# A change to a kernel

A Trainium2 kernel in Tile for eight cores. Each change is traced through the code before it is run; then its result is given, and at the end why.

## The inputs

From the reference program:

~~~python
kernel_name = 'mk_flamingo_gated_d2_seqx_r8_3b3645'
~~~

The reference program's inputs, by name, type and shape, before any split over the cores:

~~~text
x: bfloat16 [16, 100, 128]
ctx_1024: bfloat16 [16, 1444, 128]
g_xattn: bfloat16 [2]
g_ffn: bfloat16 [2]
L0_xattn_ln_m_w: bfloat16 [128]
L0_xattn_ln_m_b: bfloat16 [128]
L0_xattn_ln_l_w: bfloat16 [128]
L0_xattn_ln_l_b: bfloat16 [128]
L0_xattn_Wq: bfloat16 [128, 512]
L0_xattn_Wkv: bfloat16 [128, 1024]
L0_xattn_Wout: bfloat16 [512, 128]
L0_ffn_weight: bfloat16 [128, 128]
L0_ffn_aux_weight1: bfloat16 [128, 128]
L0_ffn_aux_weight2: bfloat16 [128, 128]
L0_ffn_bias: bfloat16 [128]
L1_xattn_Wq: bfloat16 [1024, 128]
L1_xattn_Wk: bfloat16 [1024, 128]
L1_xattn_Wv: bfloat16 [1024, 128]
L1_xattn_Wo: bfloat16 [128, 1024]
L1_xattn_bo: bfloat16 [128]
L1_ffn_W_in: bfloat16 [128, 128]
L1_ffn_in_norm_w: bfloat16 [128]
L1_ffn_Wr: bfloat16 [8, 128]
L1_ffn_expert_bias: bfloat16 [8]
L1_ffn_Wg: bfloat16 [8, 512, 128]
L1_ffn_Wu: bfloat16 [8, 512, 128]
L1_ffn_Wd: bfloat16 [8, 128, 512]
L1_ffn_enorm_w: bfloat16 [8, 128]
L1_ffn_out_norm_w: bfloat16 [128]
L1_ffn_W_out: bfloat16 [128, 128]
~~~

## The kernel

This version passes the check below.

~~~python
from concourse import mybir
F32 = mybir.dt.float32
BF = mybir.dt.bfloat16
AF = mybir.ActivationFunctionType
ALU = mybir.AluOpType
AX = mybir.AxisListType
NB = 2
NT = 100
D = 128
NK = 1444
MAIN = 1408
TAIL = NK - MAIN
NE = 8
FF = 512
EPS = 1e-5
REPS = 1.1920928955078125e-07
CORES = ("core_a", "core_b", "hbm")
def input_shard_spec():
    return {"x": (CORES, None, None), "ctx_1024": (CORES, None, None)}
def kernel(tc, ins, outs):
    nc = tc.nc
    with (
        tc.sbuf_pool(name="const", bufs=1) as cp,
        tc.sbuf_pool(name="work", bufs=2) as wk,
        tc.sbuf_pool(name="probs", bufs=6) as pp,
        tc.psum_pool(name="ps_s", bufs=2) as ps_s,
        tc.psum_pool(name="ps_o", bufs=2) as ps_o,
        tc.psum_pool(name="ps_m", bufs=2) as ps_m,
        nc.allow_low_precision(reason="bf16 matmul operands"),
    ):
        Kernel(tc, ins, outs[0], cp, wk, pp, ps_s, ps_o, ps_m).run()
class Fillers:
    def __init__(self):
        self.q = []
    def add(self, *gens):
        self.q.extend(gens)
    def advance(self, n):
        while n > 0 and self.q:
            try:
                next(self.q[0])
                n -= 1
            except StopIteration:
                self.q.pop(0)
    def drain(self):
        self.advance(10**9)
class Kernel:
    def __init__(self, tc, ins, out, cp, wk, pp, ps_s, ps_o, ps_m):
        self.tc, self.nc, self.ins, self.out = tc, tc.nc, ins, out
        self.cp, self.wk, self.pp = cp, wk, pp
        self.ps_s, self.ps_o, self.ps_m = ps_s, ps_o, ps_m
        self.fill = Fillers()
    def m(self, shape, name, dtype=F32):
        return self.ps_m.tile(shape, dtype, tag="m", name=name)
    def s2(self, name):
        return self.ps_s.tile([128, 2, 512], F32, tag="s", name=name)
    def raw_col(self, name, eng):
        raw = self.cp.tile([128, 1], BF, name=name + "_raw")
        eng.dma_start(out=raw[:], in_=self.ins[name].rearrange("(d o) -> d o", o=1))
        return raw
    def row(self, name, n, eng):
        t = self.cp.tile([128, n], BF, name=name + "_r")
        src = self.ins[name]
        src = src[:, :].flatten() if len(src.shape) > 1 else src[:]
        eng.dma_start(out=t[:], in_=src.partition_broadcast(128))
        return t
    def cvt(self, r, name):
        t = self.cp.tile([128, 1], F32, name=name)
        self.nc.vector.tensor_copy(out=t[:], in_=r[:])
        return t
    def load_ctx(self, b, eng, a, c):
        ctx = self.ins["ctx_1024"]
        if a < 11:
            eng.dma_start(
                out=self.ctx[b][:, a:c, :], in_=ctx[b, 0:MAIN, :].rearrange("(p j) d -> p j d", j=11)[:, a:c, :]
            )
        else:
            eng.dma_start(out=self.ctx[b][0:TAIL, 11, :], in_=ctx[b, MAIN:NK, :])
    def load_w1(self, n, eng):
        t = self.cp.tile([128, 8, D], BF, name="w1" + n)
        eng.dma_start(out=t[:], in_=self.ins["L1_xattn_" + n].rearrange("(k p) d -> p k d", p=128))
        self.w1[n] = t
    def startup(self):
        from concourse.masks import make_identity
        nc, cp, ins = self.nc, self.cp, self.ins
        sp, act, dve = nc.sync, nc.scalar, nc.vector
        names = {"wl": "L0_xattn_ln_l_w", "bl": "L0_xattn_ln_l_b", "wm": "L0_xattn_ln_m_w", "bm": "L0_xattn_ln_m_b"}
        self.idf = cp.tile([128, 128], F32, name="idf")
        make_identity(nc, self.idf[:])
        self.mhalf = cp.tile([128, 16], F32, name="mhalf")
        dve.memset(self.mhalf[:], -0.5)
        self.ctx = [cp.tile([128, 12, D], BF, name=f"ctx{b}") for b in range(NB)]
        self.ctxT = [cp.tile([128, 12, D], BF, name=f"ctxT{b}") for b in range(NB)]
        for b in range(NB):
            dve.memset(self.ctx[b][:, 11, :], 0.0)
        self.qTm = cp.tile([128, NB, 2, 4, NT], BF, name="qTm")
        for i in range(2):
            nc.gpsimd.memset(self.qTm[64 - 64 * i : 128 - 64 * i, :, i, :, :], 0.0)
        self.x100 = cp.tile([NT, NB, D], BF, name="x100")
        sp.dma_start(out=self.x100[:], in_=ins["x"].rearrange("b t d -> t b d"))
        self.load_ctx(0, act, 0, 4)
        self.wkv0 = cp.tile([128, 1024], BF, name="wkv0")
        sp.dma_start(out=self.wkv0[:], in_=ins["L0_xattn_Wkv"][:, :])
        raw = {"wm": self.raw_col(names["wm"], act)}
        self.wq0 = cp.tile([128, 512], BF, name="wq0")
        sp.dma_start(out=self.wq0[:], in_=ins["L0_xattn_Wq"][:, :])
        raw["wl"] = self.raw_col(names["wl"], act)
        raw["bl"] = self.raw_col(names["bl"], sp)
        self.load_ctx(0, act, 4, 11)
        self.load_ctx(0, sp, 11, 12)
        self.wm_r = self.row(names["wm"], D, sp)
        self.bm_r = self.row(names["bm"], D, sp)
        raw["bm"] = self.raw_col(names["bm"], sp)
        self.wl_r = self.row(names["wl"], D, sp)
        self.bl_r = self.row(names["bl"], D, sp)
        self.load_ctx(1, sp, 0, 11)
        self.load_ctx(1, sp, 11, 12)
        self.w1 = {}
        self.load_w1("Wq", sp)
        self.load_w1("Wk", sp)
        self.gx = self.row("g_xattn", 2, sp)
        self.gf = self.row("g_ffn", 2, sp)
        self.mvl = cp.tile([NT, NB, 2], F32, name="mv_lat")
        self.r2 = cp.tile([NT, NB], F32, name="r2")
        self.z = cp.tile([NT, NB, D], BF, name="zlat")
        self.lq = cp.tile([128, NB, NT], BF, name="lq")
        self.lk = cp.tile([128, NB, NT], BF, name="lk")
        self.kT = cp.tile([128, NB, 4, NT], BF, name="kT")
        self.qw = cp.tile([128, NB, 8, NT], BF, name="qw")
        self.lat = cp.tile([NT, NB, D], BF, name="lat")
        self.lat_stats(0)
        self.idb = cp.tile([128, 128], BF, name="idb")
        dve.tensor_copy(out=self.idb[:], in_=self.idf[:])
        self.ctx_stats(0, 0)
        self.ctx_transpose(0, 0, act.copy)
        self.wm_c = self.cvt(raw["wm"], "wm_c")
        wc = cp.tile([128, 128], BF, name="wc")
        dve.tensor_scalar(out=wc[:], in0=self.idf[:], scalar1=-1.0 / 128, scalar2=self.wm_c[:], op0=ALU.add, op1=ALU.mult)
        self.wkT = cp.tile([128, 4, D], BF, name="wkT")
        t = self.m([128, 4, D], "wkT_ps")
        for k in range(4):
            nc.tensor.matmul(t[:, k, :], lhsT=self.wkv0[:, k * 128 : (k + 1) * 128], rhs=wc[:], start=True, stop=True)
        act.copy(out=self.wkT[:], in_=t[:])
        self.lat_z(0)
        self.wl_c = self.cvt(raw["wl"], "wl_c")
        self.bl_c = self.cvt(raw["bl"], "bl_c")
        for _ in self.lat_q(0):
            pass
        self.ctx_values(0, 0, dve)
        self.ctx_transpose(0, 4, act.copy)
        self.ctx_stats(0, 4)
        self.bm_c = self.cvt(raw["bm"], "bm_c")
        self.bd = cp.tile([128, 1], F32, name="bd")
        dve.tensor_tensor(out=self.bd[:], in0=self.bl_c[:], in1=self.bm_c[:], op=ALU.subtract)
    def late_loads(self):
        nc, cp, ins = self.nc, self.cp, self.ins
        sp = nc.sync
        self.wout0 = cp.tile([128, 4, D], BF, name="wout0")
        sp.dma_start(out=self.wout0[:], in_=ins["L0_xattn_Wout"].rearrange("(k p) d -> p k d", p=128))
        self.f0 = []
        for i, n in enumerate(("L0_ffn_weight", "L0_ffn_aux_weight1", "L0_ffn_aux_weight2")):
            t = cp.tile([128, D], BF, name=f"f0_{i}")
            sp.dma_start(out=t[:], in_=ins[n][:, :])
            self.f0.append(t)
        self.fb0 = cp.tile([128, D], BF, name="fb0")
        nc.gpsimd.memset(self.fb0[:], 0.0)
        sp.dma_start(out=self.fb0[0:1, :], in_=ins["L0_ffn_bias"].rearrange("(o d) -> o d", o=1))
        bo_raw = self.raw_col("L1_xattn_bo", sp)
        self.load_w1("Wv", sp)
        self.woT1 = cp.tile([128, 8, D], BF, name="woT1")
        sp.dma_start_transpose(out=self.woT1[:], in_=ins["L1_xattn_Wo"][:, :])
        inw_raw = self.raw_col("L1_ffn_in_norm_w", sp)
        onw_raw = self.raw_col("L1_ffn_out_norm_w", sp)
        self.win = cp.tile([128, D], BF, name="win")
        sp.dma_start(out=self.win[:], in_=ins["L1_ffn_W_in"][:, :])
        self.wr = cp.tile([128, D], BF, name="wr")
        nc.gpsimd.memset(self.wr[:], 0.0)
        sp.dma_start(out=self.wr[0:NE, :], in_=ins["L1_ffn_Wr"][:, :])
        self.eb_r = self.row("L1_ffn_expert_bias", NE, sp)
        self.enw_r = self.row("L1_ffn_enorm_w", NE * D, sp)
        self.woutT = cp.tile([128, 1, D], BF, name="woutT")
        sp.dma_start_transpose(out=self.woutT[:], in_=ins["L1_ffn_W_out"][:, :])
        self.wgT = cp.tile([128, 1, NE * FF], BF, name="wgT")
        sp.dma_start_transpose(out=self.wgT[:], in_=ins["L1_ffn_Wg"].rearrange("e f d -> (e f) d"))
        self.wuT = cp.tile([128, 1, NE * FF], BF, name="wuT")
        sp.dma_start_transpose(out=self.wuT[:], in_=ins["L1_ffn_Wu"].rearrange("e f d -> (e f) d"))
        self.wdT = cp.tile([128, 4, NE * D], BF, name="wdT")
        sp.dma_start_transpose(out=self.wdT[:], in_=ins["L1_ffn_Wd"].rearrange("e d f -> (e d) f"))
        self.late_raw = dict(bo=bo_raw, inw=inw_raw, onw=onw_raw)
    def late_consts(self):
        nc, cp = self.nc, self.cp
        self.ones = cp.tile([128, 128], BF, name="ones")
        nc.gpsimd.memset(self.ones[:], 1.0)
        self.sel = cp.tile([128, 256], BF, name="sel")
        nc.gpsimd.memset(self.sel[:], 0.0)
        nc.gpsimd.memset(self.sel[:, 127:128], 1.0)
        self.erow = cp.tile([128, 16, 128], BF, name="erow")
        nc.gpsimd.tensor_copy(out=self.erow[:], in_=self.idf[:, 0:16].unsqueeze(2).to_broadcast([128, 16, 128]))
        self.rd = [cp.tile([128, NT], BF, name=f"rd{i}") for i in range(2)]
        self.nrd = 0
        for t in self.rd:
            nc.gpsimd.memset(t[:], 0.0)
        self.tgx = cp.tile([128, 2], F32, name="tgx")
        nc.scalar.activation(out=self.tgx[:], in_=self.gx[:], func=AF.Tanh)
        self.tgf = cp.tile([128, 2], F32, name="tgf")
        nc.scalar.activation(out=self.tgf[:], in_=self.gf[:], func=AF.Tanh)
    def moe_bufs(self):
        cp = self.cp
        self.oT1, self.x3T, self.hTb, self.hTf, self.actb, self.ow, self.sq = ([] for _ in range(7))
        for b in range(NB):
            for lst, name, shape, dt in (
                (self.oT1, "oT1", [128, 16, NT], BF), (self.x3T, "x3T", [128, NT], F32),
                (self.hTb, "hTb", [128, NT], BF), (self.hTf, "hTf", [128, NT], F32),
                (self.actb, "actb", [128, NE, 4, NT], BF), (self.ow, "ow", [128, NT], BF),
                (self.sq, "sq", [128, NT], BF),
            ):
                lst.append(cp.tile(shape, dt, name=f"{name}_{b}"))
    def rsqrt(self, dst, src, eps, scale=None):
        nc = self.nc
        p, n = src.shape[0], src.shape[1]
        if scale is None:
            nc.vector.tensor_scalar(out=dst, in0=src, scalar1=eps, scalar2=None, op0=ALU.add)
        else:
            nc.vector.tensor_scalar(out=dst, in0=src, scalar1=scale, scalar2=eps, op0=ALU.mult, op1=ALU.add)
        self.pow(dst)
    def pow(self, t):
        p, n = t.shape[0], t.shape[1]
        self.nc.gpsimd.tensor_tensor(out=t, in0=t, in1=self.mhalf[0:p, 0:n], op=ALU.pow)
    def stats(self, x, mv, tag):
        nc, wk = self.nc, self.wk
        st = wk.tile([128, 6], F32, name="st_" + tag, tag="st")
        p = x.shape[0]
        nc.vector.bn_stats(out=st[0:p, :], in_=x)
        nc.vector.bn_aggr(out=mv, in_=st[0:p, :])
    def norm_T(self, x, name):
        nc, wk = self.nc, self.wk
        mv = wk.tile([NT, 2], F32, name="mv_" + name, tag="mv")
        rs = wk.tile([NT, 1], F32, name="rs_" + name, tag="rs")
        self.stats(x, mv[:], name)
        self.rsqrt(rs[:], mv[:, 1:2], EPS)
        yield
        xn = wk.tile([NT, D], BF, name="xn", tag="xn")
        nc.vector.tensor_scalar(out=xn[:], in0=x, scalar1=mv[:, 0:1], scalar2=rs[:], op0=ALU.subtract, op1=ALU.mult)
        yield
        t = self.m([128, NT], "xT_ps", BF)
        nc.tensor.transpose(t[:], xn[:], self.idb[0:NT, 0:NT])
        xT = wk.tile([128, NT], BF, name="xT", tag="xT")
        nc.vector.tensor_copy(out=xT[:], in_=t[:])
        yield
        self.nT = xT
    def lat_stats(self, b):
        self.stats(self.x100[:, b, :], self.mvl[:, b, :], f"lat{b}")
        self.rsqrt(self.r2[:, b : b + 1], self.mvl[:, b, 1:2], EPS * EPS, scale=1.0 + EPS)
    def lat_z(self, b):
        self.nc.vector.tensor_scalar(
            out=self.z[:, b, :], in0=self.x100[:, b, :], scalar1=self.mvl[:, b, 0:1], scalar2=self.r2[:, b : b + 1],
            op0=ALU.subtract, op1=ALU.mult,
        )
    def lat_q(self, b):
        nc = self.nc
        zT = self.m([128, NT], "zT", BF)
        nc.tensor.transpose(zT[:], self.z[:, b, :], self.idb[0:NT, 0:NT])
        self.zT = zT
        nc.vector.tensor_scalar(
            out=self.lq[:, b, :], in0=zT[:], scalar1=self.wl_c[:], scalar2=self.bl_c[:], op0=ALU.mult, op1=ALU.add
        )
        yield
        t = self.m([128, 4, NT], "qT_ps")
        for k in range(4):
            nc.tensor.matmul(t[:, k, :], lhsT=self.wq0[:, k * 128 : (k + 1) * 128], rhs=self.lq[:, b, :], start=True, stop=True)
        nc.scalar.mul(out=self.qTm[0:64, b, 0, :, :], in_=t[0:64, :, :], mul=0.125)
        nc.vector.tensor_scalar(out=self.qTm[64:128, b, 1, :, :], in0=t[64:128, :, :], scalar1=0.125, scalar2=None, op0=ALU.mult)
        yield
        for i in range(2):
            t = self.m([128, 4, NT], "qw_ps")
            for k in range(4):
                nc.tensor.matmul(t[:, k, :], lhsT=self.wkT[:, k, :], rhs=self.qTm[:, b, i, k, :], start=True, stop=True)
            eng = (nc.scalar.copy, nc.vector.tensor_copy)[i]
            eng(out=self.qw[:, b, 4 * i : 4 * i + 4, :], in_=t[:])
            yield
    def lat_kv(self, b):
        nc = self.nc
        zT = self.m([128, NT], "zT", BF)
        nc.tensor.transpose(zT[:], self.z[:, b, :], self.idb[0:NT, 0:NT])
        nc.vector.tensor_scalar(
            out=self.lk[:, b, :], in0=zT[:], scalar1=self.wl_c[:], scalar2=self.bd[:], op0=ALU.mult, op1=ALU.add
        )
        yield
        t = self.m([128, 4, NT], "kT_ps")
        for k in range(4):
            nc.tensor.matmul(t[:, k, :], lhsT=self.wkv0[:, k * 128 : (k + 1) * 128], rhs=self.lk[:, b, :], start=True, stop=True)
        nc.vector.tensor_copy(out=self.kT[:, b, :, :], in_=t[:])
        yield
        nc.vector.tensor_tensor(out=self.lat[:, b, :], in0=self.z[:, b, :], in1=self.wl_r[0:NT, :], op=ALU.mult)
        nc.vector.tensor_tensor(out=self.lat[:, b, :], in0=self.lat[:, b, :], in1=self.bl_r[0:NT, :], op=ALU.add)
        yield
    def lat_b1(self):
        self.lat_stats(1)
        yield
        self.lat_z(1)
        yield
        yield from self.lat_q(1)
        yield from self.lat_kv(1)
    def ctx_transpose(self, b, j0, evac):
        nc = self.nc
        t = self.m([128, 4, 128], "cT_ps", BF)
        for j in range(j0, j0 + 4):
            nc.tensor.transpose(t[:, j - j0, :], self.ctx[b][:, j, :], self.idb[:])
        evac(out=self.ctxT[b][:, j0 : j0 + 4, :], in_=t[:])
    def ctx_stats(self, b, j0):
        cp = self.cp
        if not hasattr(self, "rstd"):
            self.rstd, self.vz, self.cmv = {}, {}, {}
        if b not in self.rstd:
            self.cmv[b] = cp.tile([128, 12, 2], F32, name=f"cmv{b}")
            self.rstd[b] = cp.tile([128, 12], F32, name=f"crs{b}")
            self.vz[b] = cp.tile([128, 12, D], BF, name=f"vz{b}")
        mv, rs = self.cmv[b], self.rstd[b]
        for j in range(j0, j0 + 4):
            self.stats(self.ctx[b][:, j, :], mv[:, j, :], f"c{b}")
        self.rsqrt(rs[:, j0 : j0 + 4], mv[:, j0 : j0 + 4, 1], EPS)
    def ctx_values(self, b, j0, eng):
        nc = self.nc
        mv, rs, v = self.cmv[b], self.rstd[b], self.vz[b]
        for j in range(j0, j0 + 4):
            nc.vector.tensor_scalar(
                out=v[:, j, :], in0=self.ctx[b][:, j, :], scalar1=mv[:, j, 0:1], scalar2=rs[:, j : j + 1],
                op0=ALU.subtract, op1=ALU.mult,
            )
        w = self.wm_r[:].unsqueeze(1).to_broadcast([128, 4, D])
        eng.tensor_tensor(out=v[:, j0 : j0 + 4, :], in0=v[:, j0 : j0 + 4, :], in1=w, op=ALU.mult)
        spans = [(j0, j0 + 4, 128)] if j0 < 8 else [(8, 11, 128), (11, 12, TAIL)]
        for a, c, p in spans:
            bb = self.bm_r[0:p, :].unsqueeze(1).to_broadcast([p, c - a, D])
            eng.tensor_tensor(out=v[0:p, a:c, :], in0=v[0:p, a:c, :], in1=bb, op=ALU.add)
    def ctx_gen(self, b, groups, eng):
        for j0 in groups:
            self.ctx_transpose(b, j0, self.nc.vector.tensor_copy)
            self.ctx_stats(b, j0)
            yield
            self.ctx_values(b, j0, eng)
            yield
    def ctx_values_gen(self, b, j0):
        self.ctx_values(b, j0, self.nc.vector)
        yield
    def prep_w0(self):
        nc, cp = self.nc, self.cp
        wvT = cp.tile([128, 4, D], BF, name="wvT")
        t = self.m([128, 4, D], "wvT_ps", BF)
        for k in range(4):
            nc.tensor.transpose(t[:, k, :], self.wkv0[:, 512 + k * 128 : 512 + (k + 1) * 128], self.idb[:])
        nc.vector.tensor_copy(out=wvT[:], in_=t[:])
        yield
        self.n0 = cp.tile([128, 8, D], BF, name="n0")
        for i in range(2):
            t = self.m([128, 4, D], "n0_ps")
            for k in range(4):
                sl = slice(64 * i, 64 * i + 64)
                nc.tensor.matmul(t[:, k, :], lhsT=wvT[sl, k, :], rhs=self.wout0[sl, k, :], start=True, stop=True)
            nc.vector.tensor_copy(out=self.n0[:, 4 * i : 4 * i + 4, :], in_=t[:])
            yield
        wT = cp.tile([128, 2, D], BF, name="ffT")
        t = self.m([128, 2, D], "ffT_ps", BF)
        nc.tensor.transpose(t[:, 0, :], self.f0[0][:], self.idb[:])
        nc.tensor.transpose(t[:, 1, :], self.f0[1][:], self.idb[:])
        nc.vector.tensor_copy(out=wT[:], in_=t[:])
        yield
        t = self.m([128, D], "a12_ps")
        nc.tensor.matmul(t[:], lhsT=wT[:, 1, :], rhs=self.f0[2][:], start=True, stop=True)
        a12 = cp.tile([128, D], BF, name="a12")
        nc.vector.tensor_copy(out=a12[:], in_=t[:])
        yield
        t = self.m([128, D], "wc0_ps")
        nc.tensor.matmul(t[:], lhsT=wT[:, 0, :], rhs=a12[:], start=True, stop=True)
        self.wc0 = cp.tile([128, D], BF, name="wc0")
        nc.vector.tensor_copy(out=self.wc0[:], in_=t[:])
        yield
    def heads1(self, dst, wa, wb, scale, name):
        nc = self.nc
        for i in range(2):
            sl = slice(64 * i, 64 * i + 64)
            for k0 in (0, 4):
                t = self.m([128, 4, D], name)
                for k in range(k0, k0 + 4):
                    nc.tensor.matmul(t[:, k - k0, :], lhsT=wa[sl, k, :], rhs=wb[sl, k, :], start=True, stop=True)
                o = dst[:, i * 8 + k0 : i * 8 + k0 + 4, :]
                if k0:
                    nc.scalar.mul(out=o, in_=t[:], mul=scale)
                else:
                    nc.vector.tensor_scalar(out=o, in0=t[:], scalar1=scale, scalar2=None, op0=ALU.mult)
                yield
    def prep_m1(self):
        self.m1 = self.cp.tile([128, 16, D], BF, name="m1")
        yield from self.heads1(self.m1, self.w1["Wq"], self.w1["Wk"], 0.125, "m1_ps")
        nc, cp = self.nc, self.cp
        self.bo_c = cp.tile([128, 1], F32, name="bo_c")
        nc.vector.tensor_scalar(out=self.bo_c[:], in0=self.late_raw["bo"][:], scalar1=self.tgx[:, 1:2], scalar2=None, op0=ALU.mult)
        yield
    def prep_n1(self):
        nc, cp = self.nc, self.cp
        self.n1 = cp.tile([128, 16, D], BF, name="n1")
        yield from self.heads1(self.n1, self.w1["Wv"], self.woT1, 1.0, "n1_ps")
        cen = cp.tile([128, D], BF, name="cen")
        nc.vector.tensor_scalar(out=cen[:], in0=self.idf[:], scalar1=-1.0 / 128, scalar2=None, op0=ALU.add)
        t = self.m([128, D], "winT_ps", BF)
        nc.tensor.transpose(t[:], self.win[:], self.idb[:])
        wiT = cp.tile([128, D], F32, name="wiT")
        nc.vector.tensor_copy(out=wiT[:], in_=t[:])
        cenf = cp.tile([128, D], F32, name="cenf")
        nc.vector.tensor_scalar(out=cenf[:], in0=self.idf[:], scalar1=-1.0 / 128, scalar2=None, op0=ALU.add)
        yield
        t = self.m([128, D], "cwin_ps")
        nc.tensor.matmul(t[:], lhsT=cenf[:], rhs=wiT[:], start=True, stop=True)
        self.cwin = cp.tile([128, D], F32, name="cwin")
        nc.vector.tensor_copy(out=self.cwin[:], in_=t[:])
        yield
        t = self.m([128, 128], "wrT_ps", BF)
        nc.tensor.transpose(t[:], self.wr[:], self.idb[:])
        self.wrT = cp.tile([128, NE], F32, name="wrT")
        nc.vector.tensor_copy(out=self.wrT[:], in_=t[:, 0:NE])
        self.inw_c = self.cvt(self.late_raw["inw"], "inw_c")
        self.onw_c = self.cvt(self.late_raw["onw"], "onw_c")
        yield
    def attend(self, steps, H, nq, oT):
        nc, wk, pp = self.nc, self.wk, self.pp
        hc = H // 2
        n = hc * nq
        ops = [self.ps_o.tile([128, n], F32, tag="o", name="o") for c in range(2)]
        accs = [
            wk.tile([128, 2, n], BF, name="accv", tag="accv"),
            wk.tile([128, 2, n], BF, name="accg", tag="accg"),
        ]
        last = len(steps) - 1
        pool_steps = {1, 4, 7, 10}
        groups = [[i for i in range(len(steps)) if i not in pool_steps], sorted(pool_steps)]
        P = {}
        def add(i):
            g = int(i in pool_steps)
            lst, acc, eng = groups[g], accs[g], (nc.vector, nc.gpsimd)[g]
            k = lst.index(i)
            r = steps[i]["rows"]
            if k == 1:
                eng.tensor_tensor(out=acc[:], in0=P[lst[0]][:], in1=P[i][:], op=ALU.add)
            elif k > 1:
                eng.tensor_tensor(out=acc[0:r], in0=acc[0:r], in1=P[i][0:r], op=ALU.add)
        def pv(i):
            st = steps[i]
            kr = st["v"].shape[0]
            for c in range(2):
                nc.tensor.matmul(ops[c][:], lhsT=st["v"], rhs=P[i][0:kr, c, :], start=(i == 0), stop=(i == last))
            add(i)
        for i, st in enumerate(steps):
            P[i] = pp.tile([128, 2, n], BF, name="P", tag="P")
            s = self.s2("s")
            m = st["out"]
            for c in range(2):
                st["score"](s[0:m, c, 0:n], c)
            kw = {} if st["scale"] is None else {"scale": st["scale"]}
            nc.scalar.activation(out=P[i][0:m, :, :], in_=s[0:m, :, 0:n], func=AF.Exp, **kw)
            if i > 0:
                pv(i - 1)
            yield
        pv(last)
        osb = wk.tile([128, 2, n], BF, name="osb", tag="osb")
        nc.scalar.copy(out=osb[:, 0, :], in_=ops[0][:])
        nc.vector.tensor_copy(out=osb[:, 1, :], in_=ops[1][:])
        def finish():
            dps = self.m([128, nq], "den")
            for g in range(2):
                for h in range(H):
                    nc.tensor.matmul(
                        dps[:], lhsT=self.sel[:, 127 - h : 255 - h],
                        rhs=accs[g][:].rearrange("p c n -> p (c n)")[:, h * nq : (h + 1) * nq],
                        start=(g == 0 and h == 0), stop=(g == 1 and h == H - 1),
                    )
            rd = self.rd[self.nrd % 2]
            self.nrd += 1
            nc.vector.reciprocal(out=rd[0:H, 0:nq], in_=dps[0:H, :])
            yield
            for c in range(2):
                r = self.m([128, n], "rbc")
                for h in range(hc):
                    nc.tensor.matmul(
                        r[:, h * nq : (h + 1) * nq], lhsT=self.erow[:, c * hc + h, :], rhs=rd[:, 0:nq], start=True, stop=True
                    )
                nc.vector.tensor_tensor(
                    out=oT[:, c * hc : (c + 1) * hc, :], in0=osb[:, c, :].rearrange("p (h q) -> p h q", h=hc),
                    in1=r[:].rearrange("p (h q) -> p h q", h=hc), op=ALU.mult,
                )
                yield
        self.fill.q.insert(0, finish())
    def attn0(self, b):
        nc = self.nc
        steps = []
        for j in range(12):
            def score(s, c, j=j):
                nc.tensor.matmul(s, lhsT=self.ctxT[b][:, j, :], rhs=self.qw[:, b, 4 * c : 4 * c + 4, :], start=True, stop=True)
            steps.append(dict(rows=128 if j < 11 else TAIL, out=128, score=score,
                              scale=self.rstd[b][:, j : j + 1], v=self.vz[b][:, j, :]))
        def score_lat(s, c):
            for k in range(4):
                nc.tensor.matmul(
                    s[:, k * NT : (k + 1) * NT], lhsT=self.kT[:, b, k, :],
                    rhs=self.qTm[:, b, c, k, :], start=True, stop=True,
                )
        steps.insert(11, dict(rows=NT, out=NT, score=score_lat, scale=None, v=self.lat[:, b, :]))
        self.oT0 = self.wk.tile([128, 8, NT], BF, name="oT0", tag="oT0")
        return self.attend(steps, 8, NT, self.oT0)
    def attn1(self, b, q0, q1):
        nc = self.nc
        steps = []
        for j in range(12):
            def score(s, c, j=j):
                nc.tensor.matmul(s, lhsT=self.ctxT[b][:, j, :], rhs=self.qw1[b][:, 8 * c : 8 * c + 8, q0:q1], start=True, stop=True)
            steps.append(dict(rows=128 if j < 11 else TAIL, out=128, score=score, scale=None, v=self.ctx[b][:, j, :]))
        return self.attend(steps, 16, q1 - q0, self.oT1[b][:, :, q0:q1])
    def post0(self, b, oT):
        nc, wk, cp = self.nc, self.wk, self.cp
        y = self.m([NT, D], "y0")
        for h in range(8):
            nc.tensor.matmul(y[:], lhsT=oT[:, h, :], rhs=self.n0[:, h, :], start=(h == 0), stop=(h == 7))
        x1 = wk.tile([NT, D], F32, name="x1", tag="x1")
        nc.vector.scalar_tensor_tensor(
            out=x1[:], in0=y[:], scalar=self.tgx[0:NT, 0:1], in1=self.x100[:, b, :], op0=ALU.mult, op1=ALU.add
        )
        yield
        yield from self.norm_T(x1[:], f"f{b}")
        h = self.m([NT, D], "h0")
        nc.tensor.matmul(h[:], lhsT=self.nT[:], rhs=self.wc0[:], start=True, stop=False)
        nc.tensor.matmul(h[:], lhsT=self.ones[:, 0:NT], rhs=self.fb0[:], start=False, stop=True)
        th = wk.tile([NT, D], F32, name="th", tag="th")
        nc.scalar.activation(out=th[:], in_=h[:], func=AF.Tanh)
        yield
        x2 = wk.tile([NT, D], F32, name="x2", tag="x2")
        nc.vector.scalar_tensor_tensor(out=x2[:], in0=th[:], scalar=self.tgf[0:NT, 0:1], in1=x1[:], op0=ALU.mult, op1=ALU.add)
        yield
        yield from self.norm_T(x2[:], f"q{b}")
        if not hasattr(self, "qw1"):
            self.qw1, self.x2T = {}, {}
        self.qw1[b] = qw = cp.tile([128, 16, NT], BF, name=f"qw1_{b}")
        qT = self.nT
        for h0 in range(0, 16, 4):
            t = self.m([128, 4, NT], "qw1_ps")
            for k in range(4):
                nc.tensor.matmul(t[:, k, :], lhsT=self.m1[:, h0 + k, :], rhs=qT[:], start=True, stop=True)
            nc.vector.tensor_copy(out=qw[:, h0 : h0 + 4, :], in_=t[:])
            yield
        t = self.m([128, NT], "x2T_ps")
        nc.tensor.transpose(t[:], x2[:], self.idf[0:NT, 0:NT])
        self.x2T[b] = x2T = cp.tile([128, NT], F32, name=f"x2T_{b}")
        nc.vector.tensor_scalar(out=x2T[:], in0=t[:], scalar1=self.bo_c[:], scalar2=None, op0=ALU.add)
        yield
    def chain(self, b):
        nc, wk = self.nc, self.wk
        n, q = NT, slice(0, NT)
        oT, x3T, hTb, hTf = (l[b] for l in (self.oT1, self.x3T, self.hTb, self.hTf))
        yT = self.m([128, n], "yT")
        for h in range(16):
            nc.tensor.matmul(yT[:], lhsT=self.n1[:, h, :], rhs=oT[:, h, q], start=(h == 0), stop=(h == 15))
        nc.vector.scalar_tensor_tensor(
            out=x3T[:, q], in0=yT[:], scalar=self.tgx[:, 1:2], in1=self.x2T[b][:, q], op0=ALU.mult, op1=ALU.add
        )
        yield
        u = self.m([NT, D], "u")
        nc.tensor.matmul(u[:], lhsT=x3T[:], rhs=self.cwin[:], start=True, stop=True)
        xt = self.m([NT, D], "x3n")
        nc.tensor.transpose(xt[:], x3T[:], self.idf[:])
        usb = wk.tile([NT, D], F32, name="usb", tag="usb")
        nc.vector.tensor_copy(out=usb[:], in_=u[:])
        ss = wk.tile([NT, 1], F32, name="ss", tag="ss")
        junk = wk.tile([NT, D], BF, name="junk", tag="junk")
        nc.scalar.activation(out=junk[:], in_=u[:], func=AF.Square, accum_out=ss[:])
        mv = wk.tile([NT, 2], F32, name="mv3", tag="mv")
        self.stats(xt[:], mv[:], "m")
        x3 = wk.tile([NT, D], F32, name="x3", tag="x3")
        nc.vector.tensor_copy(out=x3[:], in_=xt[:])
        rs = wk.tile([NT, 1], F32, name="rsh", tag="rsh")
        nc.vector.tensor_scalar(out=rs[:], in0=mv[:, 1:2], scalar1=REPS, scalar2=REPS * EPS, op0=ALU.mult, op1=ALU.add)
        nc.vector.scalar_tensor_tensor(out=rs[:], in0=ss[:], scalar=1.0 / 128, in1=rs[:], op0=ALU.mult, op1=ALU.add)
        self.pow(rs[:])
        yield
        dh = wk.tile([NT, NT], F32, name="dh", tag="dh")
        nc.vector.tensor_scalar(out=dh[:, 0:n], in0=self.idf[0:NT, q], scalar1=rs[:], scalar2=None, op0=ALU.mult)
        yield
        hT = self.m([128, n], "hT_ps")
        nc.tensor.matmul(hT[:], lhsT=usb[:], rhs=dh[:, 0:n], start=True, stop=True)
        nc.vector.tensor_scalar(out=hTb[:, q], in0=hT[:], scalar1=self.inw_c[:], scalar2=None, op0=ALU.mult)
        nc.scalar.mul(out=hTf[:, q], in_=hT[:], mul=self.inw_c[:])
        yield
        gate = wk.tile([NT, NE], F32, name="gate", tag="gate")
        lg = self.m([NT, NE], "lg")
        nc.tensor.matmul(lg[:], lhsT=hTf[:], rhs=self.wrT[:], start=True, stop=True)
        lb = wk.tile([NT, NE], F32, name="lb", tag="lb")
        nc.vector.tensor_tensor(out=lb[:], in0=lg[:], in1=self.eb_r[0:NT, :], op=ALU.add)
        top = wk.tile([NT, NE], F32, name="top", tag="top")
        nc.vector.max(out=top[:], in_=lb[:])
        mk = wk.tile([NT, NE], F32, name="mk", tag="mk")
        nc.vector.tensor_scalar(out=mk[:], in0=lb[:], scalar1=top[:, 1:2], scalar2=None, op0=ALU.is_ge)
        ml = wk.tile([NT, NE], F32, name="ml", tag="ml")
        sm = wk.tile([NT, 1], F32, name="sm", tag="sm")
        nc.vector.scalar_tensor_tensor(out=ml[:], in0=lg[:], scalar=-0.5, in1=mk[:], op0=ALU.mult, op1=ALU.mult)
        nc.vector.tensor_reduce(out=sm[:], in_=ml[:], axis=AX.X, op=ALU.add)
        tg = wk.tile([NT, NE], F32, name="tg", tag="tg")
        nc.scalar.activation(out=tg[:], in_=lg[:], func=AF.Tanh, bias=sm[:])
        nc.vector.scalar_tensor_tensor(out=gate[:], in0=tg[:], scalar=1.0, in1=mk[:], op0=ALU.add, op1=ALU.mult)
        self.moe_in[b] = (gate, x3)
        yield
    def moe(self, b):
        nc, wk = self.nc, self.wk
        n, q = NT, slice(0, NT)
        hTb, actb, ow, sq = (l[b] for l in (self.hTb, self.actb, self.ow, self.sq))
        gate, x3 = self.moe_in[b]
        oss = wk.tile([NT, NE], F32, name="oss", tag="oss")
        co = wk.tile([NT, NE], F32, name="co", tag="co")
        rw = wk.tile([NT, NE, D], BF, name="rw", tag="rw")
        dg = wk.tile([NT, NE, NT], BF, name="dg", tag="dg")
        eps = REPS
        def gu(e):
            t = self.s2("gu")
            for i, w in enumerate((self.wgT, self.wuT)):
                for k in range(4):
                    o = e * FF + k * 128
                    nc.tensor.matmul(t[:, i, k * n : (k + 1) * n], lhsT=w[:, 0, o : o + 128], rhs=hTb[:, q], start=True, stop=True)
            g3, u3 = (t[:, i, 0 : 4 * n].rearrange("p (k t) -> p k t", k=4) for i in range(2))
            a = wk.tile([128, 4, n], F32, name="am", tag="am")
            nc.scalar.activation(out=a[:], in_=g3, func=AF.Silu)
            nc.vector.tensor_tensor(out=actb[:, e, :, q], in0=a[:], in1=u3, op=ALU.mult)
        oe = {}
        def down(e):
            if e % 4 == 0:
                oe[e // 4] = self.ps_o.tile([NT, 4, D], F32, tag="o", name="oe")
            t = oe[e // 4]
            for k in range(4):
                nc.tensor.matmul(t[:, e % 4, :], lhsT=actb[:, e, k, :], rhs=self.wdT[:, k, e * D : (e + 1) * D], start=(k == 0), stop=(k == 3))
            j2 = wk.tile([NT, D], BF, name="junk2", tag="junk2")
            nc.scalar.activation(out=j2[:], in_=t[:, e % 4, :], func=AF.Square, accum_out=oss[:, e : e + 1])
            nc.vector.tensor_tensor(out=rw[:, e, :], in0=t[:, e % 4, :], in1=self.enw_r[0:NT, e * D : (e + 1) * D], op=ALU.mult)
        def coef(a, c):
            self.rsqrt(co[:, a:c], oss[:, a:c], eps, scale=1.0 / 128)
            nc.vector.tensor_tensor(out=co[:, a:c], in0=gate[:, a:c], in1=co[:, a:c], op=ALU.mult)
            for e in range(a, c):
                nc.vector.tensor_scalar(out=dg[:, e, 0:n], in0=self.idb[0:NT, q], scalar1=co[:, e : e + 1], scalar2=None, op0=ALU.mult)
        gu(0)
        yield
        gu(1)
        yield
        for e in range(NE):
            down(e)
            if e + 2 < NE:
                gu(e + 2)
            if e == 3:
                coef(0, 4)
            if e == 6:
                coef(4, 7)
            yield
        coef(7, 8)
        yield
        o = self.m([128, n], "moT")
        for e in range(NE):
            nc.tensor.matmul(o[:], lhsT=rw[:, e, :], rhs=dg[:, e, 0:n], start=(e == 0), stop=(e == NE - 1))
        nc.vector.tensor_scalar(out=ow[:, q], in0=o[:], scalar1=self.onw_c[:], scalar2=None, op0=ALU.mult)
        nc.scalar.activation(out=sq[:, q], in_=o[:], func=AF.Square)
        yield
        s2 = self.m([NT, 1], "s2")
        nc.tensor.matmul(s2[:], lhsT=sq[:], rhs=self.ones[:, 0:1], start=True, stop=True)
        sh = self.m([NT, D], "shat")
        nc.tensor.matmul(sh[:], lhsT=ow[:], rhs=self.woutT[:, 0, :], start=True, stop=True)
        ro = wk.tile([NT, 1], F32, name="ro", tag="ro")
        self.rsqrt(ro[:], s2[:], 4 * REPS, scale=1.0 / 128)
        nc.vector.tensor_scalar(out=ro[:], in0=ro[:], scalar1=self.tgf[0:NT, 1:2], scalar2=None, op0=ALU.mult)
        yield
        nc.vector.scalar_tensor_tensor(out=self.mine[:, b, :], in0=sh[:], scalar=ro[:], in1=x3[:], op0=ALU.mult, op1=ALU.add)
        yield
    def stage(self, main, rate):
        owed = 0.0
        for _ in main:
            owed += rate
            k = int(owed)
            owed -= k
            self.fill.advance(k)
    def run(self):
        tc, nc, cp, fill = self.tc, self.nc, self.cp, self.fill
        self.mine = cp.tile([NT, NB, D], BF, name="mine")
        every = cp.tile([NT, 8, NB * D], BF, name="every")
        ET = mybir.EngineType
        with tc.manual_schedule(engines={ET.SP, ET.PE, ET.DVE, ET.Activation, ET.Pool}):
            self.startup()
        self.late_consts()
        self.late_loads()
        self.moe_bufs()
        self.moe_in = {}
        fill.add(
            self.ctx_values_gen(0, 4), self.ctx_gen(0, (8,), nc.vector), self.lat_kv(0), self.lat_b1(), self.prep_w0(),
            self.ctx_gen(1, (0, 4, 8), nc.gpsimd), self.prep_m1(),
        )
        self.stage(self.attn0(0), 2.5)
        fill.drain()
        fill.add(self.post0(0, self.oT0))
        self.stage(self.attn0(1), 1.2)
        fill.drain()
        fill.add(self.post0(1, self.oT0), self.prep_n1())
        self.stage(self.attn1(0, 0, 50), 1.5)
        self.stage(self.attn1(0, 50, 100), 1.5)
        fill.drain()
        fill.add(self.chain(0))
        self.stage(self.attn1(1, 0, 50), 1.0)
        self.stage(self.attn1(1, 50, 100), 1.0)
        tail = Fillers()
        fill.drain()
        tail.add(self.moe(0))
        for _ in self.chain(1):
            tail.advance(2)
        tail.add(self.moe(1))
        tail.drain()
        mine = self.mine[:].rearrange("p g d -> p (g d)")
        with tc.collective(replica_groups=[list(range(8))], shared_outs=[every[:]], sems=1) as cc:
            (recv,) = cc.sems
            cc.remote_dma_broadcast_einops(every[:], mine, remote_sem=recv, repeat="R p f -> S p R f")
            cc.wait_inc(recv, 16, acquire=[every[:]])
        nc.sync.dma_start(
            out=self.out.rearrange("(r g) p d -> p r g d", r=8, g=NB),
            in_=every[:].rearrange("p r (g d) -> p r g d", g=NB),
        )
~~~

## The check

Each version is built for the chip and then run in the instruction-level simulator with its race detector on. The run must end, and the outputs must be finite and agree with the reference within bounds. A version can fail by a data race, a semaphore race, a deadlock, NaN or inf, wrong values, a read of memory that it has not written, or a refusal by the build. The simulator fills memory that was never written with NaN and refuses most reads of bytes that still belong to an earlier tile. Tile gives a tile its slot at its first write; tiles of one tag take their slots in the order in which the code first writes them, while other ready work may be reordered; a deadlock over slots is found when the kernel is built. The race detector takes semaphore waits and drains, with what follows from them, as order. Queue order serves between TensorE's matmuls and transposes, except in the row-tile case below; on another engine it does not order a compute instruction's write after an earlier compute instruction's read, whatever the distance. It also counts as data races, when nothing orders them, two engines on one PSUM bank and 32-partition quadrant, reads included; two matmuls from different row tiles of one tiling mode into one bank and quadrant; and two Pool instructions in which different Q7 cores both read or both write the same 16 partitions, the cores being counted from each operand's start partition. A wait on an engine's compute instruction covers its earlier compute instructions. Most reads of SBUF or PSUM bytes last written under another tensor's name are refused, padding included.

## Change 1, to the kernel above

~~~diff
--- before.py
+++ after.py
@@ -43,6 +43,15 @@
                 self.q.pop(0)
     def drain(self):
         self.advance(10**9)
+def mix(*gens):
+    gens = list(gens)
+    while gens:
+        for g in list(gens):
+            try:
+                next(g)
+                yield
+            except StopIteration:
+                gens.remove(g)
 class Kernel:
     def __init__(self, tc, ins, out, cp, wk, pp, ps_s, ps_o, ps_m):
         self.tc, self.nc, self.ins, self.out = tc, tc.nc, ins, out
@@ -65,7 +74,7 @@
         return t
     def cvt(self, r, name):
         t = self.cp.tile([128, 1], F32, name=name)
-        self.nc.vector.tensor_copy(out=t[:], in_=r[:])
+        self.nc.gpsimd.tensor_copy(out=t[:], in_=r[:])
         return t
     def load_ctx(self, b, eng, a, c):
         ctx = self.ins["ctx_1024"]
@@ -98,27 +107,27 @@
         self.x100 = cp.tile([NT, NB, D], BF, name="x100")
         sp.dma_start(out=self.x100[:], in_=ins["x"].rearrange("b t d -> t b d"))
         self.load_ctx(0, act, 0, 4)
+        raw = {"wm": self.raw_col(names["wm"], act)}
         self.wkv0 = cp.tile([128, 1024], BF, name="wkv0")
         sp.dma_start(out=self.wkv0[:], in_=ins["L0_xattn_Wkv"][:, :])
-        raw = {"wm": self.raw_col(names["wm"], act)}
         self.wq0 = cp.tile([128, 512], BF, name="wq0")
         sp.dma_start(out=self.wq0[:], in_=ins["L0_xattn_Wq"][:, :])
-        raw["wl"] = self.raw_col(names["wl"], act)
+        raw["wl"] = self.raw_col(names["wl"], sp)
         raw["bl"] = self.raw_col(names["bl"], sp)
-        self.load_ctx(0, act, 4, 11)
+        self.load_ctx(0, sp, 4, 11)
         self.load_ctx(0, sp, 11, 12)
         self.wm_r = self.row(names["wm"], D, sp)
         self.bm_r = self.row(names["bm"], D, sp)
         raw["bm"] = self.raw_col(names["bm"], sp)
+        self.load_ctx(1, sp, 0, 11)
+        self.load_ctx(1, sp, 11, 12)
         self.wl_r = self.row(names["wl"], D, sp)
         self.bl_r = self.row(names["bl"], D, sp)
-        self.load_ctx(1, sp, 0, 11)
-        self.load_ctx(1, sp, 11, 12)
-        self.w1 = {}
-        self.load_w1("Wq", sp)
-        self.load_w1("Wk", sp)
         self.gx = self.row("g_xattn", 2, sp)
         self.gf = self.row("g_ffn", 2, sp)
+        self.w1 = {}
+        warm = cp.tile([128, 1], F32, name="warm")
+        act.activation(out=warm[:], in_=self.mhalf[:, 0:1], func=AF.Exp)
         self.mvl = cp.tile([NT, NB, 2], F32, name="mv_lat")
         self.r2 = cp.tile([NT, NB], F32, name="r2")
         self.z = cp.tile([NT, NB, D], BF, name="zlat")
@@ -127,33 +136,50 @@
         self.kT = cp.tile([128, NB, 4, NT], BF, name="kT")
         self.qw = cp.tile([128, NB, 8, NT], BF, name="qw")
         self.lat = cp.tile([NT, NB, D], BF, name="lat")
-        self.lat_stats(0)
         self.idb = cp.tile([128, 128], BF, name="idb")
+        self.ctx_alloc(0)
+        self.ctx_alloc(1)
+        st = cp.tile([NT, 6], F32, name="st_x0")
+        dve.bn_stats(out=st[:], in_=self.x100[:, 0, :])
         dve.tensor_copy(out=self.idb[:], in_=self.idf[:])
-        self.ctx_stats(0, 0)
+        dve.bn_aggr(out=self.mvl[:, 0, :], in_=st[:])
+        self.bn(0, 0)
+        self.rsqrt(self.r2[:, 0:1], self.mvl[:, 0, 1:2], EPS * EPS, scale=1.0 + EPS)
         self.ctx_transpose(0, 0, act.copy)
-        self.wm_c = self.cvt(raw["wm"], "wm_c")
+        self.bn(0, 1)
+        self.bn(0, 2)
+        self.wm_c, self.wl_c, self.bl_c = (self.cvt(raw[k], k + "_c") for k in ("wm", "wl", "bl"))
+        self.lat_z(0)
         wc = cp.tile([128, 128], BF, name="wc")
         dve.tensor_scalar(out=wc[:], in0=self.idf[:], scalar1=-1.0 / 128, scalar2=self.wm_c[:], op0=ALU.add, op1=ALU.mult)
+        q = self.lat_q(0)
+        next(q)
+        self.bn(0, 3)
+        self.aggr(0, 0)
         self.wkT = cp.tile([128, 4, D], BF, name="wkT")
         t = self.m([128, 4, D], "wkT_ps")
         for k in range(4):
             nc.tensor.matmul(t[:, k, :], lhsT=self.wkv0[:, k * 128 : (k + 1) * 128], rhs=wc[:], start=True, stop=True)
         act.copy(out=self.wkT[:], in_=t[:])
-        self.lat_z(0)
-        self.wl_c = self.cvt(raw["wl"], "wl_c")
-        self.bl_c = self.cvt(raw["bl"], "bl_c")
-        for _ in self.lat_q(0):
+        next(q)
+        self.ctx_transpose(0, 4, act.copy)
+        for j in range(4, 6):
+            self.bn(0, j)
+        for _ in q:
             pass
-        self.ctx_values(0, 0, dve)
-        self.ctx_transpose(0, 4, act.copy)
-        self.ctx_stats(0, 4)
         self.bm_c = self.cvt(raw["bm"], "bm_c")
         self.bd = cp.tile([128, 1], F32, name="bd")
-        dve.tensor_tensor(out=self.bd[:], in0=self.bl_c[:], in1=self.bm_c[:], op=ALU.subtract)
+        nc.gpsimd.tensor_tensor(out=self.bd[:], in0=self.bl_c[:], in1=self.bm_c[:], op=ALU.subtract)
+        self.ctx_values(0, 0, dve)
+        for j in range(6, 8):
+            self.bn(0, j)
+        self.aggr(0, 4)
+        self.ctx_transpose(0, 8, act.copy)
     def late_loads(self):
         nc, cp, ins = self.nc, self.cp, self.ins
         sp = nc.sync
+        self.load_w1("Wq", sp)
+        self.load_w1("Wk", sp)
         self.wout0 = cp.tile([128, 4, D], BF, name="wout0")
         sp.dma_start(out=self.wout0[:], in_=ins["L0_xattn_Wout"].rearrange("(k p) d -> p k d", p=128))
         self.f0 = []
@@ -290,8 +316,8 @@
             nc.tensor.matmul(t[:, k, :], lhsT=self.wkv0[:, k * 128 : (k + 1) * 128], rhs=self.lk[:, b, :], start=True, stop=True)
         nc.vector.tensor_copy(out=self.kT[:, b, :, :], in_=t[:])
         yield
-        nc.vector.tensor_tensor(out=self.lat[:, b, :], in0=self.z[:, b, :], in1=self.wl_r[0:NT, :], op=ALU.mult)
-        nc.vector.tensor_tensor(out=self.lat[:, b, :], in0=self.lat[:, b, :], in1=self.bl_r[0:NT, :], op=ALU.add)
+        nc.gpsimd.tensor_tensor(out=self.lat[:, b, :], in0=self.z[:, b, :], in1=self.wl_r[0:NT, :], op=ALU.mult)
+        nc.gpsimd.tensor_tensor(out=self.lat[:, b, :], in0=self.lat[:, b, :], in1=self.bl_r[0:NT, :], op=ALU.add)
         yield
     def lat_b1(self):
         self.lat_stats(1)
@@ -306,18 +332,24 @@
         for j in range(j0, j0 + 4):
             nc.tensor.transpose(t[:, j - j0, :], self.ctx[b][:, j, :], self.idb[:])
         evac(out=self.ctxT[b][:, j0 : j0 + 4, :], in_=t[:])
+    def ctx_alloc(self, b):
+        cp = self.cp
+        if b == 0:
+            self.rstd, self.vz, self.cmv, self.cst = {}, {}, {}, {}
+        self.cst[b] = cp.tile([128, 12, 6], F32, name=f"cst{b}")
+        self.cmv[b] = cp.tile([128, 12, 2], F32, name=f"cmv{b}")
+        self.rstd[b] = cp.tile([128, 12], F32, name=f"crs{b}")
+        self.vz[b] = cp.tile([128, 12, D], BF, name=f"vz{b}")
+    def bn(self, b, j):
+        self.nc.vector.bn_stats(out=self.cst[b][:, j, :], in_=self.ctx[b][:, j, :])
+    def aggr(self, b, j0):
+        for j in range(j0, j0 + 4):
+            self.nc.vector.bn_aggr(out=self.cmv[b][:, j, :], in_=self.cst[b][:, j, :])
+        self.rsqrt(self.rstd[b][:, j0 : j0 + 4], self.cmv[b][:, j0 : j0 + 4, 1], EPS)
     def ctx_stats(self, b, j0):
-        cp = self.cp
-        if not hasattr(self, "rstd"):
-            self.rstd, self.vz, self.cmv = {}, {}, {}
-        if b not in self.rstd:
-            self.cmv[b] = cp.tile([128, 12, 2], F32, name=f"cmv{b}")
-            self.rstd[b] = cp.tile([128, 12], F32, name=f"crs{b}")
-            self.vz[b] = cp.tile([128, 12, D], BF, name=f"vz{b}")
-        mv, rs = self.cmv[b], self.rstd[b]
         for j in range(j0, j0 + 4):
-            self.stats(self.ctx[b][:, j, :], mv[:, j, :], f"c{b}")
-        self.rsqrt(rs[:, j0 : j0 + 4], mv[:, j0 : j0 + 4, 1], EPS)
+            self.bn(b, j)
+        self.aggr(b, j0)
     def ctx_values(self, b, j0, eng):
         nc = self.nc
         mv, rs, v = self.cmv[b], self.rstd[b], self.vz[b]
@@ -332,12 +364,14 @@
         for a, c, p in spans:
             bb = self.bm_r[0:p, :].unsqueeze(1).to_broadcast([p, c - a, D])
             eng.tensor_tensor(out=v[0:p, a:c, :], in0=v[0:p, a:c, :], in1=bb, op=ALU.add)
-    def ctx_gen(self, b, groups, eng):
+    def ctx_gen(self, b, groups, transpose=True):
+        nc = self.nc
         for j0 in groups:
-            self.ctx_transpose(b, j0, self.nc.vector.tensor_copy)
+            if transpose:
+                self.ctx_transpose(b, j0, nc.vector.tensor_copy)
             self.ctx_stats(b, j0)
             yield
-            self.ctx_values(b, j0, eng)
+            self.ctx_values(b, j0, nc.vector)
             yield
     def ctx_values_gen(self, b, j0):
         self.ctx_values(b, j0, self.nc.vector)
@@ -348,7 +382,7 @@
         t = self.m([128, 4, D], "wvT_ps", BF)
         for k in range(4):
             nc.tensor.transpose(t[:, k, :], self.wkv0[:, 512 + k * 128 : 512 + (k + 1) * 128], self.idb[:])
-        nc.vector.tensor_copy(out=wvT[:], in_=t[:])
+        nc.scalar.copy(out=wvT[:], in_=t[:])
         yield
         self.n0 = cp.tile([128, 8, D], BF, name="n0")
         for i in range(2):
@@ -356,7 +390,7 @@
             for k in range(4):
                 sl = slice(64 * i, 64 * i + 64)
                 nc.tensor.matmul(t[:, k, :], lhsT=wvT[sl, k, :], rhs=self.wout0[sl, k, :], start=True, stop=True)
-            nc.vector.tensor_copy(out=self.n0[:, 4 * i : 4 * i + 4, :], in_=t[:])
+            nc.scalar.copy(out=self.n0[:, 4 * i : 4 * i + 4, :], in_=t[:])
             yield
         wT = cp.tile([128, 2, D], BF, name="ffT")
         t = self.m([128, 2, D], "ffT_ps", BF)
@@ -374,7 +408,7 @@
         self.wc0 = cp.tile([128, D], BF, name="wc0")
         nc.vector.tensor_copy(out=self.wc0[:], in_=t[:])
         yield
-    def heads1(self, dst, wa, wb, scale, name):
+    def heads1(self, dst, wa, wb, name):
         nc = self.nc
         for i in range(2):
             sl = slice(64 * i, 64 * i + 64)
@@ -383,14 +417,12 @@
                 for k in range(k0, k0 + 4):
                     nc.tensor.matmul(t[:, k - k0, :], lhsT=wa[sl, k, :], rhs=wb[sl, k, :], start=True, stop=True)
                 o = dst[:, i * 8 + k0 : i * 8 + k0 + 4, :]
-                if k0:
-                    nc.scalar.mul(out=o, in_=t[:], mul=scale)
-                else:
-                    nc.vector.tensor_scalar(out=o, in0=t[:], scalar1=scale, scalar2=None, op0=ALU.mult)
+                eng = nc.scalar.copy if k0 else nc.vector.tensor_copy
+                eng(out=o, in_=t[:])
                 yield
     def prep_m1(self):
         self.m1 = self.cp.tile([128, 16, D], BF, name="m1")
-        yield from self.heads1(self.m1, self.w1["Wq"], self.w1["Wk"], 0.125, "m1_ps")
+        yield from self.heads1(self.m1, self.w1["Wq"], self.w1["Wk"], "m1_ps")
         nc, cp = self.nc, self.cp
         self.bo_c = cp.tile([128, 1], F32, name="bo_c")
         nc.vector.tensor_scalar(out=self.bo_c[:], in0=self.late_raw["bo"][:], scalar1=self.tgx[:, 1:2], scalar2=None, op0=ALU.mult)
@@ -398,7 +430,7 @@
     def prep_n1(self):
         nc, cp = self.nc, self.cp
         self.n1 = cp.tile([128, 16, D], BF, name="n1")
-        yield from self.heads1(self.n1, self.w1["Wv"], self.woT1, 1.0, "n1_ps")
+        yield from self.heads1(self.n1, self.w1["Wv"], self.woT1, "n1_ps")
         cen = cp.tile([128, D], BF, name="cen")
         nc.vector.tensor_scalar(out=cen[:], in0=self.idf[:], scalar1=-1.0 / 128, scalar2=None, op0=ALU.add)
         t = self.m([128, D], "winT_ps", BF)
@@ -430,7 +462,7 @@
             wk.tile([128, 2, n], BF, name="accg", tag="accg"),
         ]
         last = len(steps) - 1
-        pool_steps = {1, 4, 7, 10}
+        pool_steps = {1, 4, 7} if H == 16 else {2, 5, 8}
         groups = [[i for i in range(len(steps)) if i not in pool_steps], sorted(pool_steps)]
         P = {}
         def add(i):
@@ -460,18 +492,19 @@
                 pv(i - 1)
             yield
         pv(last)
+        if pool_steps:
+            nc.vector.tensor_tensor(out=accs[0][:], in0=accs[0][:], in1=accs[1][:], op=ALU.add)
         osb = wk.tile([128, 2, n], BF, name="osb", tag="osb")
         nc.scalar.copy(out=osb[:, 0, :], in_=ops[0][:])
         nc.vector.tensor_copy(out=osb[:, 1, :], in_=ops[1][:])
         def finish():
             dps = self.m([128, nq], "den")
-            for g in range(2):
-                for h in range(H):
-                    nc.tensor.matmul(
-                        dps[:], lhsT=self.sel[:, 127 - h : 255 - h],
-                        rhs=accs[g][:].rearrange("p c n -> p (c n)")[:, h * nq : (h + 1) * nq],
-                        start=(g == 0 and h == 0), stop=(g == 1 and h == H - 1),
-                    )
+            acc = accs[0][:].rearrange("p c n -> p (c n)")
+            for h in range(H):
+                nc.tensor.matmul(
+                    dps[:], lhsT=self.sel[:, 127 - h : 255 - h], rhs=acc[:, h * nq : (h + 1) * nq],
+                    start=(h == 0), stop=(h == H - 1),
+                )
             rd = self.rd[self.nrd % 2]
             self.nrd += 1
             nc.vector.reciprocal(out=rd[0:H, 0:nq], in_=dps[0:H, :])
@@ -511,8 +544,10 @@
         for j in range(12):
             def score(s, c, j=j):
                 nc.tensor.matmul(s, lhsT=self.ctxT[b][:, j, :], rhs=self.qw1[b][:, 8 * c : 8 * c + 8, q0:q1], start=True, stop=True)
-            steps.append(dict(rows=128 if j < 11 else TAIL, out=128, score=score, scale=None, v=self.ctx[b][:, j, :]))
+            steps.append(dict(rows=128 if j < 11 else TAIL, out=128, score=score, scale=0.125, v=self.ctx[b][:, j, :]))
         return self.attend(steps, 16, q1 - q0, self.oT1[b][:, :, q0:q1])
+    def post0_gen(self, b):
+        yield from self.post0(b, self.oT0)
     def post0(self, b, oT):
         nc, wk, cp = self.nc, self.wk, self.cp
         y = self.m([NT, D], "y0")
@@ -689,15 +724,14 @@
         self.moe_bufs()
         self.moe_in = {}
         fill.add(
-            self.ctx_values_gen(0, 4), self.ctx_gen(0, (8,), nc.vector), self.lat_kv(0), self.lat_b1(), self.prep_w0(),
-            self.ctx_gen(1, (0, 4, 8), nc.gpsimd), self.prep_m1(),
+            self.ctx_values_gen(0, 4), self.ctx_gen(0, (8,), False), self.lat_kv(0), self.lat_b1(),
+            self.ctx_gen(1, (0, 4)), self.prep_w0(),
         )
-        self.stage(self.attn0(0), 2.5)
+        self.stage(self.attn0(0), 2.0)
+        fill.add(self.ctx_gen(1, (8,)), mix(self.post0_gen(0), self.prep_m1()))
+        self.stage(self.attn0(1), 2.0)
         fill.drain()
-        fill.add(self.post0(0, self.oT0))
-        self.stage(self.attn0(1), 1.2)
-        fill.drain()
-        fill.add(self.post0(1, self.oT0), self.prep_n1())
+        fill.add(mix(self.post0_gen(1), self.prep_n1()))
         self.stage(self.attn1(0, 0, 50), 1.5)
         self.stage(self.attn1(0, 50, 100), 1.5)
         fill.drain()
~~~

### Trace

1. Hunks in order.
- `mix` is a new round-robin over generators.
- `cvt` moves from Vector to Pool; its tiles are [128,1].
- Startup DMA order and queues change: the `wl` column and ctx0 4:11 move to SP, and Wq/Wk of layer 1 move to `late_loads`. A `warm` Exp is added.
- Startup computation is reordered around `bn`, `aggr`, `ctx_alloc` and stepwise `lat_q(0)`. `bd` moves to Pool, and the transpose of ctx0 8:12 moves into startup.
- `lat_kv` puts the two `lat` ops on Pool.
- `ctx_stats` splits, with statistics in the new `cst` tiles; `ctx_gen` gains `transpose`.
- `prep_w0` puts two kinds of PSUM copy on Activation.
- `heads1` loses its scale; `attn1` gains `scale=0.125`.
- `pool_steps` changes; `accs[1]` is folded into `accs[0]`; the denominator uses H matmuls.
- `post0_gen` is new; `run` reorders the fillers and drops one drain.

2. `mix`: each pass walks `list(gens)`, advances each generator once and removes the finished ones. With lengths 14 and 5 it yields 19 times. Removal acts on the original list while the copy is iterated, so nothing is skipped.

3. Pool `cvt` and `bd`: SBUF [128,1] operands only, so the ban on GpSimd touching PSUM is not met. `bd` reads `bl_c` and `bm_c`, both written by earlier Pool copies on the same partitions, and Tile adds the dependency wait. Legal.

4. Startup order, as a question of cycles. DVE: bn of x, `idb`, aggr, bn 0, rsqrt add, bn 1 and 2, `lat_z` (needs the Pool pow), `wc` (needs `wm_c`), `lq` (needs zT and `wl_c`). Pool: mask work, memsets, pow of r2, three casts. PE: cT_ps, zT, wkT_ps, qT_ps, cT_ps, two qw_ps.
The `m` tag has two slots. wkT_ps takes cT_ps's slot, freed by the Activation copy, which follows only `warm`. qT_ps takes zT's slot, freed by `lq`. Every wait points backwards in program order. `warm` reads `mhalf`, memset earlier. No cycle appears.

5. Statistics: `bn(0,0..3)` precede `aggr(0,0)`. `bn(0,4..5)` and `bn(0,6..7)` precede `aggr(0,4)`. Columns 8..11 come from `ctx_gen(0,(8,),False)`, which calls `ctx_stats` and then `ctx_values`; `ctxT[0]` 8..11 come from the startup transpose. Batch 1 gets 0, 4 and 8 from two `ctx_gen` calls. `ctx[b][:, 11, :]` is memset before the tail load. All `cst` bytes are written first.

6. Exp scale: m1 loses 0.125, and the same 0.125 goes into `AF.Exp` for every layer-1 step. n1 had scale 1.0. The algebra agrees.

7. `attend` sums. H=8 has 13 steps and pool steps 2, 5, 8: `accg` starts at i=5 from P[2]+P[5], then i=8. Vector's list starts 0, 1, so step 1 writes the full `accv`. Step 11 adds 100 rows and step 12 adds 36. H=16: pool 1, 4, 7 start at i=4; Vector starts 0, 2. Both accumulators are full at first write. The fold `accs[0]+accs[1]` comes after `pv(last)`, and `finish` then runs H matmuls with start at h=0 and stop at h=H-1. The count is right.

8. `run`, first stage. Filler yields: 1 + 2 + 3 + 9 + 4 + 6 = 25 (`lat_b1` is 1+1+4+3; `prep_w0` is 1+2+1+1+1). `attn0(0)` yields 13 times at rate 2.0, giving 26 advances. The queue empties, so the removed drain is not missed there. After the 13th yield, `self.fill.q.insert(0, finish())` leaves `[finish for batch 0]`.

9. Which tile does `post0_gen(0)` see? The old line was `fill.add(self.post0(0, self.oT0))`, where the argument is evaluated at the call. The new body is `yield from self.post0(b, self.oT0)`, whose `self.oT0` is evaluated only at the first `next`. Next comes `self.stage(self.attn0(1), 2.0)`. `attn0` contains no yield of its own; it is a plain function that executes `self.oT0 = self.wk.tile([128, 8, NT], BF, name="oT0", tag="oT0")` before it returns `self.attend(...)`. That argument is evaluated before `stage` advances any filler. So `self.oT0` is already batch 1's tile.

10. Run by hand. Queue: finish(0) with 3 yields, `ctx_gen(1,(8,))` with 2, then mix with 19. Main step i=0 advances 2, i=1 advances 2, and i=2 advances the last of `ctx_gen` and then the first `next` of mix. That enters `post0_gen(0)`, and `post0(0, oT)` emits `nc.tensor.matmul(y[:], lhsT=oT[:, h, :], ...)` for h=0..7 on batch 1's tile.

Does anything write that tile before? Its only writer is `finish` of `attn0(1)`, through `out=oT[:, c * hc : (c + 1) * hc, :]`, and that generator is inserted only after batch 1's 13th step. The 26 advances of this stage cover 3+2+19 = 24, so all of `post0(0)` is traced before the writer exists. Batch 0's tile, which finish(0) fills through its own `oT` argument, is never read.

11. Could Tile order the read after the write? Dependencies follow the traced accesses. The read comes first, so the later write waits behind it and not the reverse. The tile has no slot at the read, since the slot comes with the first write. The read is therefore of data no instruction has written, on every schedule. Even taken as a fresh second slot of `oT0`, its bytes hold the NaN fill.

12. Remaining places. Batch 1's `post0_gen(1)` runs after `fill.drain()` has run finish(1), and no `attn0` call follows, so its tile is right. In mix, `prep_m1` sets `self.m1` in round 1 and `bo_c` in round 5, while `post0` first reads m1 in its tenth advance. `ctx_gen(1,(8,))` is traced by main step 2, ahead of step 8, which reads those columns. `wout0` and `w1` are loaded in `late_loads` before any filler.

13. Weighing: the reordered startup, the scales and the sums hold. The late binding of `self.oT0` is certain: batch 0's projection reads batch 1's output tile before its first write. It is expected to be met as a read of unwritten memory; a NaN report or a slot deadlock at build are the weaker alternatives for the same fault.

Verdict before the run: it reads memory that it has not written, or goes out of bounds (chance of passing: 3 in 100).

### Result

The version read memory that it had not written, or went out of bounds.

~~~text
concourse.bass_interp.WorkerFailure: Worker process crashed during simulation: 1 (exit code 1), 2 (exit code 1), 3 (exit code 1), 4 (exit code 1), 5 (exit code 1), 6 (exit code 1), 7 (exit code 1), 8 (exit code 1)
Worker 1 raised RuntimeError: Attempt to read data for sbuf tensor oT0_613 (id: 118) accessed memory that's uninitialized
(The other workers' errors are in this exception's `raised`, and on stderr.)
~~~

## Trying a fix

Steps 9 to 11 found it: `oT0_613` is batch 1's `oT0` tile, which `post0_gen(0)` looks up too late. The repair can bind batch 0's tile when the filler is queued; passing `self.oT0` to `post0` does so. `post0_gen(1)` has the same slip, harmless there.

~~~diff
--- before.py
+++ after.py
@@ -547,6 +547,4 @@
             steps.append(dict(rows=128 if j < 11 else TAIL, out=128, score=score, scale=0.125, v=self.ctx[b][:, j, :]))
         return self.attend(steps, 16, q1 - q0, self.oT1[b][:, :, q0:q1])
-    def post0_gen(self, b):
-        yield from self.post0(b, self.oT0)
     def post0(self, b, oT):
         nc, wk, cp = self.nc, self.wk, self.cp
@@ -729,8 +727,8 @@
         )
         self.stage(self.attn0(0), 2.0)
-        fill.add(self.ctx_gen(1, (8,)), mix(self.post0_gen(0), self.prep_m1()))
+        fill.add(self.ctx_gen(1, (8,)), mix(self.post0(0, self.oT0), self.prep_m1()))
         self.stage(self.attn0(1), 2.0)
         fill.drain()
-        fill.add(mix(self.post0_gen(1), self.prep_n1()))
+        fill.add(mix(self.post0(1, self.oT0), self.prep_n1()))
         self.stage(self.attn1(0, 0, 50), 1.5)
         self.stage(self.attn1(0, 50, 100), 1.5)
~~~

The argument is now evaluated before `attn0(1)` rebinds the name, and `finish` of batch 0, first in the queue, writes that tile before `post0` reads it. Both batches' tiles fit the two `work` buffers. The 24 yields, the order of `m` tiles and the start of each filler stay as they were. What remains is a second fault behind the first, such as a race or a rounding excess after batch 0's projection; none is visible, so passing is likely. Chance of passing: 88 in 100.

The patched version passed the check.

The run confirms the forecast: with both `self.oT0` arguments bound at the call, the kernel passes the simulator's check; it was not run on a chip. The patch cures the fault, adds no order and gives up none of the change's overlap; only the wrapper `post0_gen` goes. The second call already got batch 1's tile, so its edit guards against a later reordering and is not proven by a run of its own. The code shows no further place to mend.

## Why change 1 failed

The rule comes from Python: a generator body evaluates its expressions only as it is advanced, from the first `next` on, while an argument in a call is evaluated at the call. Before the change, `fill.add(self.post0(0, self.oT0))` took batch 0's tile ahead of `attn0(1)`, and that early evaluation was the protection.

A chip would be harmed too (not run): by the code, batch 0's output would be built from SBUF bytes its attention never produced.

The trace in hindsight. The forecast of the trace was right, by the real cause. Steps 9 and 10 decided it and hold; step 11 holds in that no schedule repairs the read. The yield counts were redone: 25 filler yields against 26 advances in the first stage, then 3 + 2 + 19 = 24 against 26. Step 4 is inexact in several places: its PE list omits the last cT_ps, from `self.ctx_transpose(0, 8, act.copy)`, its DVE and Pool lists stop before the end of `startup`, and the Activation copy that frees the first cT_ps also follows two DMA starts on that queue. All of these still point backwards in program order, so its conclusion stands. The patched version keeps the reordered startup, Pool casts, moved scale and folded sums, so its pass settles those doubts for the simulator. The trace named no second fault, and the run showed none.

To carry over. When an eager generator call is wrapped in another generator, check each `self` attribute in the wrapper's body: it is read at the first `next` or later, and a plain function called in between, such as `attn0`, may have rebound it.
